# A change to a kernel

A Trainium2 kernel in Tile for eight cores. Each change is traced through the code before it is run; then its result is given, and at the end why.

## The reference

~~~python
import numpy as np
import jax
import jax.numpy as jnp
def _softmax(x, axis=-1):
    return jax.nn.softmax(x, axis=axis)
def _gelu(x):
    return jax.nn.gelu(x, approximate=True)
def _silu(x):
    return jax.nn.silu(x)
def _sigmoid(x):
    return jax.nn.sigmoid(x)
def _layernorm(x, axis=-1, eps=1e-05):
    m = jnp.mean(x, axis=axis, keepdims=True)
    v = jnp.var(x, axis=axis, keepdims=True)
    return (x - m) / jnp.sqrt(v + eps)
def _scatter_add(tgt, idx, src, axis=0):
    return tgt.at[idx].add(src)
def _segment_sum(src, seg, n):
    return jax.ops.segment_sum(src, seg, n)
kernel_name = 'mk_flamingo_gated_d1_seqx_r2_960585'
def setup_float32(seed: int=0):
    np.random.seed(seed)
    _w = jnp.asarray
    def _rec_inputs():
        import jax
        import jax.numpy as jnp
        _rk = jax.random.key(0)
        x = 0.0003765 + 1 * jax.random.normal(jax.random.fold_in(_rk, 1), (8, 512, 1024), jnp.float32)
        _lenS = 512 - jax.random.randint(jax.random.fold_in(_rk, 7), (8,), 0, max(1, 512 // 4) + 1, jnp.int32)
        _lenS2 = 512 - jax.random.randint(jax.random.fold_in(_rk, 8), (8,), 0, max(1, 512 // 4) + 1, jnp.int32)
        _ctx_2048P = jax.random.normal(jax.random.fold_in(_rk, 11), (8, 16, 1024), jnp.float32)
        _ctx_2048c = jax.random.dirichlet(jax.random.fold_in(_rk, 511), 0.3 * jnp.ones((16,), jnp.float32), (8, 512))
        _ctx_2048t = jnp.einsum('bsk,bkd->bsd', _ctx_2048c, _ctx_2048P)
        _ctx_2048t = _ctx_2048t * jax.lax.rsqrt(jnp.mean(jnp.square(_ctx_2048t)) + 1e-12) * 0.953939
        ctx_2048 = -0.000292821 + 1.00034 * (_ctx_2048t + 0.3 * jax.random.normal(jax.random.fold_in(_rk, 611), (8, 512, 1024), jnp.float32))
        _g = jax.random.normal(jax.random.fold_in(_rk, 9001), (2, 1), jnp.float32)
        _g = jnp.sign(_g) * jnp.maximum(jnp.abs(_g), 1.0) + (_g == 0) * 1.0
        g_xattn = _g[0]
        g_ffn = _g[1]
        return (x, ctx_2048, g_xattn, g_ffn)
    x, ctx_2048, g_xattn, g_ffn = _rec_inputs()
    def _L0_xattn_setup():
        import jax, jax.numpy as jnp
        import numpy as np
        key = jax.random.key(0)
        k1, k2, k3, k4, k5 = jax.random.split(key, 5)
        B, D_MODEL, L = (2, 512, 1024)
        HEAD_DIM = 8
        H = D_MODEL // HEAD_DIM
        return {'k': jax.random.normal(k1, (B, D_MODEL, L), dtype=jnp.float32), 'v': jax.random.normal(k2, (B, D_MODEL, L), dtype=jnp.float32), 'q': jax.random.normal(k3, (B, D_MODEL, L), dtype=jnp.float32), 'ssm_kernel': jax.random.normal(k4, (H, L), dtype=jnp.float32), 'D': jax.random.normal(k5, (H,), dtype=jnp.float32), 'head_dim': HEAD_DIM}
    _L0_xattn_all = _L0_xattn_setup()
    _L0_xattn_in = {k: v for k, v in _L0_xattn_all.items() if k in ('ssm_kernel', 'D')}
    del _L0_xattn_all
    def _L0_ffn_setup():
        import jax, jax.numpy as jnp
        import numpy as np
        B, S, H = (4, 1024, 1024)
        E = 8
        F = H // E
        TOPK = 2
        LORA_R = 16
        LORA_SCALE = 1.0
        key = jax.random.key(0)
        ks = jax.random.split(key, 7)
        x = jax.random.normal(ks[0], (B, S, H), dtype=jnp.float32)
        G = jax.random.normal(ks[1], (H, E), dtype=jnp.float32)
        gate_w = jax.random.normal(ks[2], (E, F, H), dtype=jnp.float32) * np.float32(np.sqrt(2.0 / H))
        up_w = jax.random.normal(ks[3], (E, F, H), dtype=jnp.float32) * np.float32(np.sqrt(2.0 / H))
        down_w = jax.random.normal(ks[4], (E, H, F), dtype=jnp.float32) * np.float32(np.sqrt(2.0 / F))
        lora_A = jax.random.normal(ks[5], (E, LORA_R, H), dtype=jnp.float32) * np.float32(np.sqrt(2.0 / H))
        lora_B = jax.random.normal(ks[6], (E, H, LORA_R), dtype=jnp.float32) * np.float32(np.sqrt(2.0 / LORA_R))
        return {'x': x, 'G': G, 'gate_w': gate_w, 'up_w': up_w, 'down_w': down_w, 'lora_A': lora_A, 'lora_B': lora_B}
    _L0_ffn_all = _L0_ffn_setup()
    _L0_ffn_in = {k: v for k, v in _L0_ffn_all.items() if k in ('G', 'gate_w', 'up_w', 'down_w', 'lora_A', 'lora_B')}
    del _L0_ffn_all
    return {'x': x, 'ctx_2048': ctx_2048, 'g_xattn': g_xattn, 'g_ffn': g_ffn, 'L0_xattn_ssm_kernel': _L0_xattn_in['ssm_kernel'], 'L0_xattn_D': _L0_xattn_in['D'], 'L0_ffn_G': _L0_ffn_in['G'], 'L0_ffn_gate_w': _L0_ffn_in['gate_w'], 'L0_ffn_up_w': _L0_ffn_in['up_w'], 'L0_ffn_down_w': _L0_ffn_in['down_w'], 'L0_ffn_lora_A': _L0_ffn_in['lora_A'], 'L0_ffn_lora_B': _L0_ffn_in['lora_B']}
def reference_float32(x, ctx_2048, g_xattn, g_ffn, L0_xattn_ssm_kernel, L0_xattn_D, L0_ffn_G, L0_ffn_gate_w, L0_ffn_up_w, L0_ffn_down_w, L0_ffn_lora_A, L0_ffn_lora_B):
    import jax
    import jax.numpy as jnp
    def _L0_xattn_ref(k, v, q, ssm_kernel, D, head_dim):
        import jax, jax.numpy as jnp
        import numpy as np
        B, HD, L = k.shape
        H = HD // head_dim
        fft_size = 2 * L
        k_ = k.reshape(B, H, head_dim, L)
        v_ = v.reshape(B, H, head_dim, L)
        q_ = q.reshape(B, H, head_dim, L)
        kv = jnp.einsum('bhil,bhjl->bijhl', k_, v_)
        kv_f = jnp.fft.rfft(kv, n=fft_size)
        kernel_f = jnp.fft.rfft(ssm_kernel, n=fft_size)
        y = jnp.fft.irfft(kv_f * kernel_f, n=fft_size)[..., :L]
        out = y + kv * D[None, None, None, :, None]
        out = jnp.einsum('bijhl,bhil->bjhl', out, q_)
        out = jnp.transpose(out, (0, 2, 1, 3)).reshape(B, H * head_dim, L)
        return out.astype(k.dtype)
    def _L0_ffn_ref(x, G, gate_w, up_w, down_w, lora_A, lora_B):
        import jax, jax.numpy as jnp
        import numpy as np
        B, S, H = (4, 1024, 1024)
        E = 8
        F = H // E
        TOPK = 2
        LORA_R = 16
        LORA_SCALE = 1.0
        scores = jax.nn.softmax(jnp.einsum('bsh,he->bse', x, G), axis=-1)
        value, indices = jax.lax.top_k(scores, TOPK)
        onehot = jax.nn.one_hot(indices, E, dtype=value.dtype)
        w = jnp.einsum('bsk,bske->bse', value, onehot)
        gate = jax.nn.silu(jnp.einsum('bsh,efh->bsef', x, gate_w))
        up = jnp.einsum('bsh,efh->bsef', x, up_w)
        gated = gate * up
        out = jnp.einsum('bsef,bse,ehf->bsh', gated, w, down_w)
        lr = jnp.einsum('bsh,erh->bser', x, lora_A)
        out = out + LORA_SCALE * jnp.einsum('bser,bse,ehr->bsh', lr, w, lora_B)
        return out
    x = x + jnp.tanh(g_xattn[0]) * _L0_xattn_ref(ctx_2048, ctx_2048, _layernorm(x, axis=-1), L0_xattn_ssm_kernel, L0_xattn_D, 8)
    x = x + jnp.tanh(g_ffn[0]) * _L0_ffn_ref(_layernorm(x, axis=-1), L0_ffn_G, L0_ffn_gate_w, L0_ffn_up_w, L0_ffn_down_w, L0_ffn_lora_A, L0_ffn_lora_B)
    return x
_drawn_inputs = setup_float32
def setup_float32(seed=0):
    import zlib
    import numpy as np
    out = dict(_drawn_inputs(seed))
    spreads = {}
    factors = {}
    for name, (base, spread) in spreads.items():
        noise = np.random.default_rng([zlib.crc32(name.encode()), seed]).standard_normal(out[name].shape)
        drawn = base * np.exp(spread * noise) if base else spread * noise
        out[name] = jnp.asarray(drawn.astype(out[name].dtype))
    for name, factor in factors.items():
        out[name] = (out[name] * factor).astype(out[name].dtype)
    return out
def setup_inputs():
    return {k: jnp.asarray(v).astype(jnp.bfloat16) for k, v in setup_float32(0).items()}
def reference(**inputs):
    out = reference_float32(**{k: v.astype(jnp.float32) for k, v in inputs.items()})
    return jax.tree.map(lambda v: v.astype(jnp.bfloat16), out)
~~~

## The kernel

This version passes the check below.

~~~python
from concourse import bass, mybir
import concourse.tile as tile
from concourse.libnrt import (
    PhysicalAddress,
    TRN2_NUM_CORES_PER_NODE,
    get_dma_mask_from_physical,
    logical_to_physical_core_id,
)
BF = mybir.dt.bfloat16
F32 = mybir.dt.float32
ALU = mybir.AluOpType
ACTF = mybir.ActivationFunctionType
NB = 8
L = 1024
NK = 8
HC = 8
E = 8
GROUP = [list(range(8))]
def input_shard_spec():
    shard = ("core_a", "core_b", "hbm")
    return {
        "x": (None, shard, None),
        "ctx_2048": (None, shard, None),
        "L0_xattn_ssm_kernel": (shard, None),
        "L0_xattn_D": (shard,),
    }
def V(t, off, *dims):
    b = t[:]
    return bass.AP(b.tensor, b.offset + off, [b.ap[0], *[list(d) for d in dims]])
def D_(t, off, *dims):
    b = t[tuple(slice(None) for _ in t.shape)]
    return bass.AP(b.tensor, b.offset + off, [list(d) for d in dims])
NARM = 4 * TRN2_NUM_CORES_PER_NODE
def chip(arm):
    first = arm.logical - arm.logical % 8
    return [logical_to_physical_core_id(first + r, arm.node_id_4 & 1, trn_type="TRN2") for r in range(8)]
def to_root(arm):
    root = chip(arm)[0]
    me = arm.pa.phys
    return arm.logical % 8, root, get_dma_mask_from_physical(me, root)
def kernel(tc: tile.TileContext, ins: dict, outs: list) -> None:
    nc = tc.nc
    x, ctx = ins["x"], ins["ctx_2048"]
    ssm, Dv = ins["L0_xattn_ssm_kernel"], ins["L0_xattn_D"]
    out = outs[0]
    pid = nc.sync.partition_id()
    order = [2, 3, 4, 5, 6, 7, 0, 1]
    from contextlib import ExitStack
    with ExitStack() as st:
        const = st.enter_context(tc.sbuf_pool(name="const", bufs=1))
        xin = st.enter_context(tc.sbuf_pool(name="xin", bufs=1))
        tp_ = st.enter_context(tc.sbuf_pool(name="toep", bufs=1))
        rows = st.enter_context(tc.sbuf_pool(name="rows", bufs=2))
        scr = st.enter_context(tc.sbuf_pool(name="scr", bufs=3))
        kvp = st.enter_context(tc.sbuf_pool(name="kvp", bufs=2))
        small = st.enter_context(tc.sbuf_pool(name="small", bufs=3))
        karp = st.enter_context(tc.sbuf_pool(name="karp", bufs=1))
        ffn = st.enter_context(tc.sbuf_pool(name="ffn", bufs=2))
        x1p = st.enter_context(tc.sbuf_pool(name="x1p", bufs=3))
        rec = st.enter_context(tc.sbuf_pool(name="rec", bufs=1))
        ps_y = st.enter_context(tc.psum_pool(name="ps_y", bufs=2))
        ps_m = st.enter_context(tc.psum_pool(name="ps_m", bufs=2))
        ps_f = st.enter_context(tc.psum_pool(name="ps_f", bufs=4))
        ident = const.tile([128, 128], BF, name="ident")
        nc.gpsimd.memset(ident[:], 1.0)
        nc.gpsimd.affine_select(out=ident[:], in_=ident[:], pattern=[[-1, 128]], base=0,
                                channel_multiplier=1, compare_op=ALU.is_equal, fill=0.0)
        flip = const.tile([128, 128], BF, name="flip")
        nc.gpsimd.memset(flip[:], 1.0)
        nc.gpsimd.affine_select(out=flip[:], in_=flip[:], pattern=[[1, 128]], base=-127,
                                channel_multiplier=1, compare_op=ALU.is_equal, fill=0.0)
        ones = const.tile([128, 128], BF, name="ones")
        nc.gpsimd.memset(ones[:], 1.0 / L)
        cst = const.tile([128, 2], F32, name="cst")
        nhalf, euler = cst[:, 0:1], V(cst, 1, [0, E])
        nc.gpsimd.memset(nhalf, -0.5)
        nc.gpsimd.memset(cst[:, 1:2], 2.718281828459045)
        pieces = [(0, 0, L), (1, 0, L), (2, 0, 512), (2, 512, 512)] + [(3, c, 256) for c in range(0, L, 256)]
        in_sbuf = (2, 3)
        halved = [(3, 0), (3, 768)]
        nsem = len(pieces) + len(halved)
        lands = {}
        for i, (t, c0, w) in enumerate(pieces):
            if t in in_sbuf:
                land = rec.tile([128, 8, w], BF, name=f"land{i}")
                lands[t, c0] = i, land, land[:, 1:8, :]
            else:
                land = nc.dram_tensor(f"land{i}", [8, 8, 16, w], BF)
                lands[t, c0] = i, land, land[:, :, :, :]
        xt, ct, tt, S = {}, {}, {}, {}
        def spd(dma):
            if "sp" in S:
                tc.add_manual_dep(dma.ins, S["sp"].name, mybir.DependencyInfo(
                    mybir.DependencyClass.NoSync, mybir.DependencyReason.DATA), reason="load order")
            S["sp"] = dma.ins
        def load_rows(t, which="cx"):
            a, b = order[2 * t], order[2 * t + 1]
            for (src, d, nm) in ((ctx, ct, "ct"), (x, xt, "xt")):
                if nm[0] not in which:
                    continue
                tl = xin.tile([128, L], BF, name=f"{nm}{t}")
                if b == a + 1:
                    spd(nc.sync.dma_start(out=tl[:], in_=src[:, 8 * a:8 * a + 16, :].rearrange("b s l -> s b l")))
                else:
                    spd(nc.sync.dma_start(out=tl[0:64, :], in_=src[:, 8 * a:8 * a + 8, :].rearrange("b s l -> s b l")))
                    spd(nc.sync.dma_start(out=tl[64:128, :], in_=src[:, 8 * b:8 * b + 8, :].rearrange("b s l -> s b l")))
                d[t] = tl
        def load_toep(h):
            T = tp_.tile([128, L], BF, name=f"T{h}")
            if h == order[0]:
                nc.scalar.dma_start(out=T[:], in_=D_(ssm, h * L - 127, [1, 128], [1, L]))
            elif h == order[1]:
                spd(nc.sync.dma_start(out=T[:], in_=D_(ssm, h * L - 127, [1, 128], [1, L])))
            elif h in order[6:]:
                nc.scalar.dma_start(out=T[:], in_=D_(hpad, h * (L + 128) + 1, [1, 128], [1, L]))
            else:
                spd(nc.sync.dma_start(out=T[:], in_=D_(hpad, h * (L + 128) + 1, [1, 128], [1, L])))
            tt[h] = T
        hpad = nc.dram_tensor("hpad", [HC, 128 + L], BF)
        def pad_kernels():
            z = scr.tile([128, L], BF, name="scr")
            zero = const.tile([HC, 128], BF, name="zero")
            d8 = const.tile([HC, 1], BF, name="d8")
            nc.gpsimd.memset(zero[:], 0.0)
            nc.gpsimd.dma_start(out=z[0:HC, :], in_=ssm[:, :])
            nc.gpsimd.dma_start(out=d8[:], in_=D_(Dv, 0, [1, HC], [1, 1]))
            S["z"] = z, zero, d8
        def store_pad():
            z, zero, d8 = S["z"]
            nc.gpsimd.tensor_tensor(z[0:HC, 0:1], z[0:HC, 0:1], d8[:], ALU.add)
            nc.gpsimd.dma_start(out=hpad[:, 0:128], in_=zero[:])
            nc.gpsimd.dma_start(out=hpad[:, 128:], in_=z[0:HC, :])
        def fix_toep(h):
            T = tt[h]
            nc.gpsimd.affine_select(out=T[:, 0:128], in_=T[:, 0:128], pattern=[[1, 128]], base=-127,
                                    channel_multiplier=1, compare_op=ALU.is_ge, fill=0.0)
            return nc.vector.scalar_tensor_tensor(out=T[:, 0:128], in0=flip[:], scalar=Dbc[:, h:h + 1],
                                                  in1=T[:, 0:128], op0=ALU.mult, op1=ALU.add)
        gv = const.tile([128, 2], BF, name="gv")
        Dbc = const.tile([128, HC], BF, name="Dbc")
        tg = const.tile([128, 2], F32, name="tg")
        load_toep(order[0])
        nc.scalar.activation(tg[:, 0:1], nhalf, ACTF.Silu)
        def load_consts():
            pad_kernels()
            spd(nc.sync.dma_start(out=gv[:, 0:1], in_=D_(ins["g_xattn"], 0, [0, 128], [1, 1])))
            spd(nc.sync.dma_start(out=gv[:, 1:2], in_=D_(ins["g_ffn"], 0, [0, 128], [1, 1])))
        Wg = const.tile([128, NK, E * 128], BF, name="Wg")
        Wu = const.tile([128, NK, E * 128], BF, name="Wu")
        Wx = const.tile([128, NK, 144], BF, name="Wx")
        Wd = const.tile([128, E + 1, L], BF, name="Wd")
        lbn, lbT = (V(lands[3, 768][1], L * j, [128, 8], [1, 128]) for j in range(2))
        gw = ins["L0_ffn_gate_w"][:, :, :].rearrange("e f h -> (e f) h")
        uw = ins["L0_ffn_up_w"][:, :, :].rearrange("e f h -> (e f) h")
        la = ins["L0_ffn_lora_A"][:, :, :].rearrange("e r h -> (e r) h")
        def load_wx():
            spd(nc.sync.dma_start(out=Wx[:, :, 128:136], in_=ins["L0_ffn_G"][:, :].rearrange("(k p) e -> p k e", p=128)))
            spd(nc.sync.dma_start_transpose(out=Wx[:, :, 0:128], in_=la))
        def load_w(W, w, hf):
            spd(nc.sync.dma_start_transpose(out=W[:, :, hf * 512:hf * 512 + 512], in_=w[hf * 512:hf * 512 + 512, :]))
        def load_wd(hf):
            dw = ins["L0_ffn_down_w"][4 * hf:4 * hf + 4, :, :].rearrange("e h f -> (e h) f")
            b = Wd[:, 4 * hf:4 * hf + 4, :].rearrange("p e h -> p (e h)").unsqueeze(1)
            spd(nc.sync.dma_start_transpose(out=b, in_=dw))
        def load_lora_b():
            spd(nc.sync.dma_start(out=lbn, in_=ins["L0_ffn_lora_B"][:, :, :].rearrange("e (p q) r -> p e (q r)", p=128)))
        def prep_lora_b():
            lb2 = scr.tile([128, 8, 128], BF, name="scr")
            land = lands[3, 768][1]
            nc.gpsimd.tensor_copy(V(lb2, 0, [16, 8], [128, 8], [1, 16]), V(land, 0, [128, 8], [16, 8], [1, 16]))
            spd(nc.sync.dma_start_transpose(out=lbT, in_=lb2[:].rearrange("p q r -> p (q r)")))
        def place_lora_b():
            nc.scalar.copy(V(Wd, E * L, [8, 128], [1, 8]), V(lands[3, 768][1], L, [1, 128], [128, 8]))
        def load_xT(t):
            xT = xin.tile([128, NK, 128], BF, name=f"xT{t}")
            spd(nc.sync.dma_start_transpose(out=xT[:], in_=xt[t][:]))
            S["xT", t] = xT
        def wrap_k(t, h, eng, b0=0, b1=NK):
            kT = S["k", t]
            eng.tensor_copy(kT[:, h, b0:b1, 64:96], kT[:, h, b0:b1, 0:32])
        def k_rev(t):
            cr = S["cr", t] = scr.tile([128, L], BF, name="scr")
            nc.gpsimd.tensor_copy(V(cr, 0, [128, NK], [1, 128]), V(ct[t], 127, [128, NK], [-1, 128]))
        def k_rev0(h, b0, b1):
            if "cr0" not in S:
                S["cr0"] = scr.tile([128, L], BF, name="scr")
            o, i = (t[64 * h:64 * h + 64, :] for t in (S["cr0"], ct[0]))
            (nc.scalar.copy if h else nc.vector.tensor_copy)(
                bass.AP(o.tensor, o.offset + b0 * 128, [o.ap[0], [128, b1 - b0], [1, 128]]),
                bass.AP(i.tensor, i.offset + b0 * 128 + 127, [i.ap[0], [128, b1 - b0], [-1, 128]]))
        def k_T0(h, *cuts):
            if h == 0:
                S["k", 0] = rows.tile([128, 2, NK, 96], BF, name="kT")
            kT = S["k", 0]
            r = slice(64 * h, 64 * h + 64)
            ps = ps_m.tile([128, NK, 64], BF, name="m")
            for b0, b1 in cuts:
                for k in range(b0, b1):
                    nc.tensor.transpose(ps[:, k, :], S["cr0"][r, k * 128:(k + 1) * 128], ident[r, r])
                nc.scalar.copy(kT[:, h, b0:b1, 0:64], ps[:, b0:b1, :])
                if b1 < NK:
                    warm_pe(2)
        def k_T(t):
            kT = S["k", t] = rows.tile([128, 2, NK, 96], BF, name="kT")
            cr = S["cr", t]
            if t < 2:
                ps = ps_m.tile([128, NK, 128], BF, name="m")
                for k in range(NK):
                    nc.tensor.transpose(ps[:, k, :], cr[:, k * 128:(k + 1) * 128], ident[:])
                for h in range(2):
                    nc.scalar.copy(kT[:, h, :, 0:64], ps[:, :, h * 64:h * 64 + 64])
            else:
                for h in range(2):
                    spd(nc.sync.dma_start_transpose(out=kT[:, h, :, 0:64], in_=cr[h * 64:h * 64 + 64, :]))
        def k_wrap(t):
            for h in range(2):
                wrap_k(t, h, nc.gpsimd)
        def q_stats(t):
            xs = xt[t]
            stt = small.tile([128, 2, 6], F32, name="bst")
            mv = small.tile([128, 2], F32, name="mv")
            rs = small.tile([128, 1], F32, name="rs")
            for c in range(2):
                nc.vector.bn_stats(stt[:, c, :], xs[:, c * 512:(c + 1) * 512])
            nc.vector.bn_aggr(mv[:], stt[:])
            nc.gpsimd.tensor_scalar(rs[:], mv[:, 1:2], 1e-5, None, ALU.add)
            nc.gpsimd.tensor_tensor(rs[:], rs[:], nhalf, ALU.pow)
            nc.gpsimd.tensor_tensor(rs[:], rs[:], tg[:, 0:1], ALU.mult)
            S["st", t] = mv, rs
        def q_norm(t):
            mv, rs = S["st", t]
            qn = scr.tile([128, L], BF, name="scr")
            nc.vector.tensor_scalar(qn[:], xt[t][:], mv[:, 0:1], rs[:], ALU.subtract, ALU.mult)
            S["qn", t] = qn
        def q_sum(t):
            qn = S["qn", t] = scr.tile([128, L], BF, name="scr")
            sums = S["sums", t] = small.tile([128, 4], F32, name="sums")
            nc.scalar.activation(qn[:], xt[t][:], ACTF.Copy, accum_out=sums[:, 0:1])
            nc.gpsimd.tensor_scalar(sums[:, 1:2], sums[:, 0:1], -1.0 / L, None, ALU.mult)
        def q_var(t):
            qn, sums = S["qn", t], S["sums", t]
            nc.scalar.activation(qn[:], xt[t][:], ACTF.Square, bias=sums[:, 1:2], accum_out=sums[:, 2:3])
        def q_rstd(t):
            sums = S["sums", t]
            rs = sums[:, 3:4]
            nc.gpsimd.tensor_scalar(rs, sums[:, 2:3], 1.0 / L, 1e-5, ALU.mult, ALU.add)
            nc.gpsimd.tensor_tensor(rs, rs, nhalf, ALU.pow)
            nc.gpsimd.tensor_tensor(rs, rs, tg[:, 0:1], ALU.mult)
            nc.gpsimd.tensor_tensor(sums[:, 1:2], sums[:, 1:2], rs, ALU.mult)
        def q_scale(t):
            sums = S["sums", t]
            nc.scalar.activation(S["qn", t][:], xt[t][:], ACTF.Identity, bias=sums[:, 1:2], scale=sums[:, 3:4])
        def q_T(t):
            qn = S["qn", t]
            qe = rows.tile([128, 2, NK, 128], BF, name="qe")
            if t < 2:
                ps2 = ps_m.tile([128, NK, 128], BF, name="m")
                for k in range(NK):
                    nc.tensor.transpose(ps2[:, k, :], qn[:, k * 128:(k + 1) * 128], ident[:])
            for h in range(2):
                if t < 2:
                    nc.scalar.copy(qe[:, h, :, 32:96], ps2[:, :, h * 64:h * 64 + 64])
                else:
                    spd(nc.sync.dma_start_transpose(out=qe[:, h, :, 32:96], in_=qn[h * 64:h * 64 + 64, :]))
            x1T = x1p.tile([128, NK, 128], BF, name="x1T")
            S["row", t] = qe, x1T
        def q_wrap(t):
            qe = S["row", t][0]
            for h in range(2):
                nc.gpsimd.tensor_copy(qe[:, h, :, 8:32], qe[:, h, :, 72:96])
                S["wrap", t] = nc.gpsimd.tensor_copy(qe[:, h, :, 96:128], qe[:, h, :, 32:64]).ins
        def kvm(i, b0=0, b1=NK):
            t, hh = divmod(i, 2)
            kT = S["k", t]
            if b0 == 0:
                S["kv", i] = kvp.tile([128, NK, 288], BF, name="kv")
            kv = S["kv", i]
            ko = hh * NK * 96 + b0 * 96
            n = b1 - b0
            nc.vector.tensor_tensor(V(kv, b0 * 288, [288, n], [64, 4], [1, 64]),
                                    V(kT, ko, [96, n], [0, 4], [1, 64]),
                                    V(kT, ko, [96, n], [8, 4], [1, 64]), ALU.mult)
            if b1 == NK:
                ko = hh * NK * 96
                nc.vector.tensor_tensor(V(kv, 256, [288, NK], [1, 32]),
                                        V(kT, ko, [96, NK], [1, 32]),
                                        V(kT, ko + 32, [96, NK], [1, 32]), ALU.mult)
        def kar_T(i):
            T = tt[order[i]]
            S["TS", i] = V(tt[order[i - 4]], 0, [128, 5], [1, 128])
            t3 = T[:].rearrange("p (d c) -> p d c", c=128)
            nc.gpsimd.tensor_tensor(S["TS", i], t3[:, 1:6, :], t3[:, 3:8, :], ALU.add)
        def kar_u(i, eng):
            kv = S["kv", i]
            ud = S["ud", i] = V(tt[order[0 if i < 7 else 4]], i % 2 * 512, [256, 2], [1, 256])
            eng.tensor_tensor(ud, kv[:, 0:2, 0:256], kv[:, 2:4, 0:256], ALU.subtract)
        def conv(i, mid={}):
            T = tt[order[i]]
            kv = S["kv", i]
            ye = kvp.tile([128, NK, 4, 88], BF, name="ye")
            y4 = kvp.tile([128, NK, 32], BF, name="y4")
            S["y", i] = ye, y4
            kar = ("ud", i) in S
            def blk(d):
                return T[:, d * 128:(d + 1) * 128]
            def main(p):
                return V(ye, 2 * p * 352 + 24, [352, 2], [88, 4], [1, 64])
            def tail(p, src):
                nc.scalar.copy(V(ye, 2 * p * 352 + 88, [352, 2], [88, 3], [1, 24]), src)
            def done(p):
                return V(ye, 2 * p * 352 + 24 + 88 + 40, [352, 2], [88, 3], [1, 24])
            def by_groups(b):
                return V(b, 0, [256, 2], [64, 4], [1, 64])
            def last_four():
                b4 = ps_m.tile([128, NK, 32], F32, name="m")
                for d in range(NK):
                    nc.tensor.matmul(b4[:, d:NK, :], blk(d), kv[:, 0:NK - d, 256:288],
                                     start=d == 0, stop=d == NK - 1)
                nc.scalar.copy(y4[:], b4[:])
            def pair(yb, W, src, j, start=False, stop=False):
                lo, md, hi = W
                nc.tensor.matmul(yb[:], md, src[:, j:j + 2, 0:256], start=start, stop=False)
                if lo is not None:
                    nc.tensor.matmul(yb[:, 0, :], lo, src[:, j + 1, 0:256], start=False, stop=False)
                nc.tensor.matmul(yb[:, 1, :], hi, src[:, j, 0:256], start=False, stop=stop)
            for p in range(2 if kar else 4):
                yb = ps_y.tile([128, 2, 256], F32, name="y")
                for d in range(2 * p + 2):
                    if d <= 2 * p:
                        nc.tensor.matmul(yb[:], blk(d), kv[:, 2 * p - d:2 * p - d + 2, 0:256],
                                         start=d == 0, stop=False)
                    else:
                        nc.tensor.matmul(yb[:, 1, :], blk(d), kv[:, 0, 0:256], start=False, stop=True)
                nc.scalar.copy(main(p), by_groups(yb))
                tail(p, V(yb, 64 + 40, [256, 2], [64, 3], [1, 24]) if p or not kar else done(p))
                if p in mid:
                    mid[p]()
            if kar:
                ud, TS = S["ud", i], S["TS", i]
                yp = ps_y.tile([128, 2, 256], F32, name="y")
                pair(yp, [blk(3), blk(4), blk(5)], ud, 0, start=True, stop=True)
                P = karp.tile([128, 2, 256], BF, name="P")
                nc.scalar.copy(P[:], yp[:])
                last_four()
                y2 = ps_y.tile([128, 2, 256], F32, name="y")
                pair(y2, [None, blk(0), blk(1)], kv, 4, start=True)
                pair(y2, [TS[:, j, :] for j in (0, 1, 2)], kv, 2, stop=True)
                if 2 in mid:
                    mid[2]()
                y3 = ps_y.tile([128, 2, 256], F32, name="y")
                pair(y3, [None, blk(0), blk(1)], kv, 6, start=True)
                pair(y3, [blk(1), blk(2), blk(3)], kv, 4)
                pair(y3, [TS[:, j, :] for j in (2, 3, 4)], kv, 0, stop=True)
                def evict():
                    for p, yb, op in ((2, y2, ALU.add), (3, y3, ALU.subtract)):
                        nc.vector.tensor_tensor(main(p), by_groups(yb), by_groups(P), op)
                        tail(p, done(p))
                S["evict", i] = evict
            else:
                last_four()
        def conv_evict(i):
            S["evict", i]()
        def prod_y4(i, eng):
            t, hh = divmod(i, 2)
            qe = S["row", t][0]
            ye, y4 = S["y", i]
            Z = S["w", i] = kvp.tile([128, NK, 8, 64], BF, name="Z")
            eng.tensor_tensor(V(Z, 256, [512, NK], [32, 2], [1, 32]),
                              V(y4, 0, [32, NK], [0, 2], [1, 32]),
                              V(qe, hh * NK * 128 + 64, [128, NK], [32, 2], [1, 32]), ALU.mult)
        def prod_mul(i):
            t, hh = divmod(i, 2)
            qe = S["row", t][0]
            ye, y4 = S["y", i]
            qo = hh * NK * 128
            if ("w", i) not in S:
                prod_y4(i, nc.vector)
            Z = S["w", i]
            nc.vector.tensor_tensor(V(Z, 0, [512, NK], [64, 4], [1, 64]),
                                    V(ye, 24, [352, NK], [88, 4], [1, 64]),
                                    V(qe, qo + 32, [128, NK], [8, 4], [1, 64]), ALU.mult)
            nc.vector.tensor_tensor(V(Z, 320, [512, NK], [64, 3], [1, 64]),
                                    V(ye, 88 + 16, [352, NK], [80, 3], [1, 64]),
                                    V(qe, qo + 24, [128, NK], [-8, 3], [1, 64]), ALU.mult)
        def prod_sum(i):
            prod_sum1(i)
            prod_sum2(i)
        def prod_sum1(i):
            Z = S["w", i]
            nc.vector.tensor_tensor(V(Z, 0, [512, NK], [1, 256]), V(Z, 0, [512, NK], [1, 256]),
                                    V(Z, 256, [512, NK], [1, 256]), ALU.add)
        def prod_sum2(i):
            Z = S["w", i]
            nc.vector.tensor_tensor(V(Z, 256, [512, NK], [1, 128]), V(Z, 0, [512, NK], [1, 128]),
                                    V(Z, 128, [512, NK], [1, 128]), ALU.add)
            nc.vector.tensor_tensor(Z[:, :, 6, :], Z[:, :, 4, :], Z[:, :, 5, :], ALU.add)
            t, hh = divmod(i, 2)
            x1T = S["row", t][1]
            nc.vector.tensor_tensor(x1T[:, :, hh * 64:hh * 64 + 64], S["xT", t][:, :, hh * 64:hh * 64 + 64],
                                    S["w", i][:, :, 6, :], ALU.add)
        def prod(i):
            prod_mul(i)
            prod_sum(i)
        def ffn_pre(t):
            x1T = S["row", t][1]
            pre = S["pre", t] = scr.tile([128, L], BF, name="scr")
            nc.gpsimd.tensor_tensor(pre[:, 0:512], V(x1T, 0, [1, 512]), V(x1T, 512, [1, 512]), ALU.add)
            nc.gpsimd.tensor_tensor(pre[:, 512:768], pre[:, 0:256], pre[:, 256:512], ALU.add)
            nc.gpsimd.tensor_tensor(pre[:, 768:896], pre[:, 512:640], pre[:, 640:768], ALU.add)
        def ffn_mean(t):
            x1T = S["row", t][1]
            mean = ps_m.tile([128, 128], F32, name="m")
            nc.tensor.matmul(mean[:], ones[:], S["pre", t][:, 768:896], start=True, stop=True)
            xc = ffn.tile([128, NK, 128], BF, name="xc")
            nc.vector.tensor_tensor(xc[:], x1T[:], V(mean, 0, [0, NK], [1, 128]), ALU.subtract)
            S["xc", t] = xc
        def ffn_sq(t):
            sq = scr.tile([128, NK, 128], BF, name="scr")
            nc.scalar.activation(sq[:], S["xc", t][:], ACTF.Square)
            S["sq", t] = sq
        def ffn_ms(t):
            xc, sq = S["xc", t], S["sq", t]
            ms = ps_m.tile([128, 137], F32, name="m")
            for k in range(NK):
                nc.tensor.matmul(ms[:, 136:137], sq[:, k, :], ones[:, 0:1], start=k == 0, stop=k == NK - 1)
            for k in range(NK):
                nc.tensor.matmul(ms[:, 0:136], xc[:, k, :], Wx[:, k, 0:136], start=k == 0, stop=k == NK - 1)
            rstd = small.tile([128, 1], F32, name="rstd")
            nc.vector.tensor_scalar(rstd[:], ms[:, 136:137], 1e-5, None, ALU.add)
            nc.gpsimd.tensor_tensor(rstd[:], rstd[:], nhalf, ALU.pow)
            S["rstd", t] = ms, rstd
        def ffn_exp(t):
            ms, rstd = S["rstd", t]
            lg = small.tile([128, E], F32, name="lg")
            nc.vector.tensor_scalar(lg[:], ms[:, 128:136], rstd[:], None, ALU.mult)
            m8 = small.tile([128, 8], F32, name="m8")
            nc.vector.max(m8[:], lg[:])
            nc.vector.tensor_scalar(lg[:], lg[:], m8[:, 0:1], None, ALU.subtract)
            ex = small.tile([128, E], F32, name="ex")
            nc.gpsimd.tensor_tensor(ex[:], euler, lg[:], ALU.pow)
            S["ms", t] = ms, rstd, m8, ex
        def ffn_wr(t):
            ms, rstd, m8, ex = S["ms", t]
            sm = small.tile([128, 1], F32, name="sm")
            nc.vector.reduce_sum(sm[:], ex[:], axis=mybir.AxisListType.X)
            nc.vector.max(m8[:], ex[:])
            nc.vector.memset(m8[:, 2:8], -1.0)
            wr = small.tile([128, E], F32, name="wr")
            nc.vector.match_replace(wr[:], m8[:], ex[:], 0.0)
            nc.vector.tensor_tensor(wr[:], ex[:], wr[:], ALU.subtract)
            nc.vector.reciprocal(sm[:], sm[:])
            nc.vector.tensor_scalar(sm[:], sm[:], rstd[:], tg[:, 1:2], ALU.mult, ALU.mult)
            nc.vector.tensor_scalar(wr[:], wr[:], sm[:], None, ALU.mult)
            S["ffn", t] = S["row", t][1], S["xc", t], ms, rstd, wr
        def slot(e):
            return 4 if e == E else e + (e > 3)
        def ffn_gu(t, e0, n, between=None, now=True):
            xc = S["xc", t]
            if e0 == 0:
                gd = ffn.tile([128, (E + 1) * 128], BF, name="gd")
                gT = ffn.tile([128, E + 1, 128], BF, name="gT")
                S["g", t] = S["row", t][1], gd, gT
            w = n * 128
            g = ps_f.tile([128, w], F32, name="f")
            u = ps_f.tile([128, w], F32, name="f")
            for k in range(NK):
                nc.tensor.matmul(g[:], xc[:, k, :], Wg[:, k, e0 * 128:e0 * 128 + w],
                                 start=k == 0, stop=k == NK - 1)
            if between:
                between()
            for k in range(NK):
                nc.tensor.matmul(u[:], xc[:, k, :], Wu[:, k, e0 * 128:e0 * 128 + w],
                                 start=k == 0, stop=k == NK - 1)
            S["gu", t, e0] = g, u
            if now:
                ffn_gd(t, e0, n)
        def ffn_gd(t, e0, n):
            x1T, xc, ms, rstd, wr = S["ffn", t]
            x1T, gd, gT = S["g", t]
            g, u = S["gu", t, e0]
            w = n * 128
            if e0 == 0:
                nc.vector.tensor_tensor(V(gd, slot(E) * 128, [16, 8], [1, 16]), V(ms, 0, [16, 8], [1, 16]),
                                        V(wr, 0, [1, 8], [0, 16]), ALU.mult)
            sg = ffn.tile([128, w], BF, name="sg")
            nc.scalar.activation(sg[:], g[:], ACTF.Silu, scale=rstd[:])
            for e in range(n):
                nc.vector.tensor_scalar(sg[:, e * 128:(e + 1) * 128], sg[:, e * 128:(e + 1) * 128],
                                        wr[:, e0 + e:e0 + e + 1], None, ALU.mult)
            nc.vector.tensor_tensor(gd[:, slot(e0) * 128:slot(e0) * 128 + w], u[:], sg[:], ALU.mult)
        def ffn_tp(t, es):
            x1T, gd, gT = S["g", t]
            s0, n = slot(es[0]), len(es)
            if t == 0:
                spd(nc.sync.dma_start_transpose(out=gT[:, s0:s0 + n, :], in_=gd[:, s0 * 128:(s0 + n) * 128]))
                return
            gp = (ps_m if t == 3 else ps_f).tile([128, 5, 128], BF, name="m" if t == 3 else "f")
            for j in range(n):
                nc.tensor.transpose(gp[:, j, :], gd[:, (s0 + j) * 128:(s0 + j + 1) * 128], ident[:])
            nc.scalar.copy(gT[:, s0:s0 + n, :], gp[:, 0:n, :])
        def ffn_o(t, c0, w, es=(0, 1, 2, 3, E, 4, 5, 6, 7), o=None):
            x1T, gd, gT = S["g", t]
            if o is None:
                o = ps_f.tile([128, w], F32, name="f")
                for k in range(w // 128 if t == 3 else 0):
                    nc.tensor.matmul(o[:, k * 128:(k + 1) * 128], x1T[:, c0 // 128 + k, :], ident[:],
                                     start=k == 0, stop=False)
            for e in es:
                nc.tensor.matmul(o[:], gT[:, slot(e), :], Wd[:, e, c0:c0 + w],
                                 start=e == 0 and t < 3, stop=e == 7)
            return o
        def x1_rows(t):
            x1T = S["row", t][1]
            spd(nc.sync.dma_start_transpose(out=xt[t][:].rearrange("p (k l) -> p k l", k=NK),
                                            in_=x1T[:].rearrange("p k s -> p (k s)")))
        def ffn_out(t, c0, w, o, eng):
            dst = lands[t, c0][1][:, 0, :] if t in in_sbuf else ct[t][:, c0:c0 + w]
            if eng == nc.gpsimd:
                nc.scalar.copy(dst, o[:])
                eng.tensor_tensor(dst, dst, xt[t][:, c0:c0 + w], ALU.add)
            elif eng == nc.scalar:
                eng.copy(dst, o[:])
            elif t == 3:
                eng.tensor_copy(dst, o[:])
            else:
                eng.tensor_tensor(dst, o[:], xt[t][:, c0:c0 + w], ALU.add)
            if t in in_sbuf:
                send(t, dst, c0, w)
        def send(t, ob, c0, w):
            slot, land, dest = lands[t, c0]
            parts = [(slot, 0, 128)]
            if (t, c0) in halved:
                parts = [(slot, 0, 64), (len(pieces) + halved.index((t, c0)), 64, 128)]
            if "cc" not in S:
                S["cc"] = st.enter_context(tc.collective(
                    replica_groups=GROUP, shared_outs=[d for _, _, d in lands.values()], sems=nsem + 1))
                for sig in S["cc"].barrier_signals:
                    tc.add_manual_dep(sig, S["gate"].name, mybir.DependencyInfo(
                        mybir.DependencyClass.NoSync, mybir.DependencyReason.DATA), reason="after the last transpose")
            cc = S["cc"]
            own = 1 if t in in_sbuf else 0
            for arm in tc.SwitchCoreId([mybir.EngineType.Pool], n=NARM):
                me, root, mask = to_root(arm)
                pa = PhysicalAddress.from_phys(root)
                for sem, p0, p1 in parts if me >= own else ():
                    to = land[p0:p1, me, :] if t in in_sbuf else land[:, me, :, :].rearrange("b s l -> s b l")
                    cc.remote_dma(to, ob[p0:p1, :], remote_sem=cc.sems[sem], pid=pa.pnc, routing_id=pa.rid,
                                  dma_engine_mask=mask, local_sem=cc.sems[nsem] if t == 3 else None)
                if t == 3 and c0 + w == L and me >= own:
                    mine = [lands[k][1][:, 0, :] for k in lands if k[0] == 3]
                    sent = len(mine) + sum(k[0] == 3 for k in halved)
                    cc.wait_inc(cc.sems[nsem], sent * bin(mask).count("1"),
                                acquire_for_writing=mine, block_collective=True)
                if me == 0:
                    total = sum(bin(get_dma_mask_from_physical(q, root)).count("1") for q in chip(arm)[own:])
                    for sem, p0, p1 in parts:
                        cc.wait_inc(cc.sems[sem], total, acquire=[land[p0:p1, 1:8, :] if t in in_sbuf else dest])
            s0 = order[2 * t] * 8
            if t in in_sbuf:
                for _, p0, p1 in parts:
                    nc.sync.dma_start(out=D_(out, (s0 + p0 // 8) * L + c0, [L, (p1 - p0) // 8], [64 * L, 64], [1, w]),
                                      in_=land[p0:p1, :, :], cond=pid == 0)
            else:
                for q in range(2):
                    nc.sync.dma_start(
                        out=out[4 * q:4 * q + 4, :, c0:c0 + w].rearrange("b (r s) l -> (b r) s l", r=8)[:, s0:s0 + 16, :],
                        in_=land[4 * q:4 * q + 4, :, :, :].rearrange("b r s l -> (b r) s l"), cond=pid == 0)
        ct[0] = xin.tile([128, L], BF, name="ct0")
        for j in range(2):
            h = order[j]
            spd(nc.sync.dma_start(out=ct[0][64 * j:64 * j + 64, :], in_=ctx[:, 8 * h:8 * h + 8, :].rearrange("b s l -> s b l")))
        spd(nc.sync.dma_start(out=Dbc[:], in_=D_(Dv, 0, [0, 128], [1, HC])))
        load_rows(0, "x")
        load_toep(order[1])
        load_consts()
        load_rows(1)
        wsrc = Wd[:, E, 0:256]
        nc.vector.memset(wsrc, 1.0)
        def warm_pe(n):
            sink = ps_f.tile([128, 512], F32, name="f")
            for _ in range(n):
                nc.tensor.matmul(sink[:, 0:256], wsrc[:, 0:128], wsrc, start=True, stop=True)
        PE, DVE, POOL, ACT = (mybir.EngineType.PE, mybir.EngineType.DVE, mybir.EngineType.Pool,
                              mybir.EngineType.Activation)
        early, late = (0, 1, 2, 3, E), (4, 5, 6, 7)
        with tc.manual_schedule(engines={PE, DVE, POOL, ACT}):
            warm_pe(11)
            k_rev0(0, 0, 2)
            k_rev0(0, 2, NK)
            k_T0(0, (0, 2), (2, NK))
            wrap_k(0, 0, nc.vector, 0, 2)
            fix_toep(order[0])
            kvm(0, 0, 2)
            wrap_k(0, 0, nc.vector, 2, NK)
            kvm(0, 2, 4)
            kvm(0, 4, NK)
            k_rev0(1, 0, NK)
            warm_pe(3)
            nc.scalar.activation(tg[:], gv[:], ACTF.Tanh)
            fix_toep(order[1])
            store_pad()
            load_xT(0)
            load_rows(2)
            load_wx()
            load_toep(order[2])
            load_toep(order[3])
            k_rev(1)
            conv(0, {1: lambda: k_T0(1, (0, NK)), 2: lambda: k_T(1)})
            q_stats(0)
            wrap_k(0, 1, nc.vector)
            kvm(1)
            q_norm(0)
            k_wrap(1)
            q_stats(1)
            kvm(2)
            load_lora_b()
            load_w(Wg, gw, 0)
            load_xT(1)
            q_norm(1)
            conv(1, {0: lambda: q_T(0), 2: lambda: q_T(1)})
            q_wrap(0)
            prod_y4(0, nc.gpsimd)
            prod(0)
            q_wrap(1)
            k_rev(2)
            prod_y4(1, nc.gpsimd)
            load_w(Wu, uw, 0)
            k_T(2)
            k_wrap(2)
            kvm(3)
            conv(2)
            load_toep(order[4])
            load_toep(order[5])
            load_rows(3)
            prod(1)
            kvm(4)
            load_w(Wg, gw, 1)
            prep_lora_b()
            ffn_pre(0)
            conv(3)
            prod_y4(2, nc.gpsimd)
            prod_mul(2)
            load_xT(2)
            load_w(Wu, uw, 1)
            k_rev(3)
            prod_y4(3, nc.gpsimd)
            kar_T(5)
            conv(4, {0: lambda: ffn_mean(0), 2: lambda: ffn_sq(0)})
            prod_sum(2)
            q_sum(2)
            kvm(5)
            ffn_ms(0)
            q_var(2)
            load_wd(0)
            q_rstd(2)
            ffn_exp(0)
            prod_mul(3)
            prod_sum1(3)
            ffn_wr(0)
            ffn_gu(0, 0, 4)
            prod_sum2(3)
            q_scale(2)
            q_T(2)
            place_lora_b()
            load_toep(order[6])
            load_toep(order[7])
            kar_u(5, nc.gpsimd)
            q_wrap(2)
            ffn_tp(0, early)
            load_wd(1)
            ffn_gu(0, 4, 4)
            q_sum(3)
            ffn_pre(1)
            prod_y4(4, nc.gpsimd)
            ffn_tp(0, late)
            conv(5)
            q_var(3)
            prod_mul(4)
            ffn_mean(1)
            ffn_sq(1)
            q_rstd(3)
            q_scale(3)
            kar_T(6)
            k_T(3)
            k_wrap(3)
            q_T(3)
            load_xT(3)
            x1_rows(0)
            x1_rows(1)
            o0 = ffn_o(0, 0, 512, early)
            prod_sum(4)
            conv_evict(5)
            o1 = ffn_o(0, 512, 512, early)
            ffn_gu(1, 0, 4, lambda: (ffn_ms(1), ffn_o(0, 0, 512, late, o0), ffn_o(0, 512, 512, late, o1)), now=False)
            kar_T(7)
            kvm(6)
            kar_u(6, nc.gpsimd)
            ffn_exp(1)
            prod_y4(5, nc.gpsimd)
            prod_mul(5)
            kvm(7)
            q_wrap(3)
            kar_u(7, nc.gpsimd)
            prod_sum(5)
            x1_rows(2)
            ffn_wr(1)
            ffn_pre(2)
            ffn_out(0, 0, 512, o0, nc.gpsimd)
            ffn_out(0, 512, 512, o1, nc.gpsimd)
            S["gate"] = nc.gpsimd.tensor_tensor(S["sums", 3][:, 0:1], xt[2][:, 0:1], S["xT", 3][:, 0, 0:1], ALU.add).ins
        with tc.manual_schedule(engines={PE, DVE}):
            send(0, ct[0][:], 0, L)
            ffn_gd(1, 0, 4)
            conv(6)
            ffn_gu(1, 4, 4, lambda: ffn_mean(2), now=False)
            conv_evict(6)
            ffn_sq(2)
            ffn_gd(1, 4, 4)
            prod_mul(6)
            prod_sum1(6)
            conv(7, {2: lambda: (ffn_ms(2), ffn_tp(1, early))})
            prod_sum2(6)
            ffn_exp(2)
            conv_evict(7)
            prod_mul(7)
            ffn_wr(2)
            prod_sum(7)
            ffn_pre(3)
            ffn_tp(1, late)
            for hf in range(2):
                ffn_out(1, hf * 512, 512, ffn_o(1, hf * 512, 512), nc.gpsimd)
            send(1, ct[1][:], 0, L)
            ffn_gu(2, 0, 4)
            ffn_gu(2, 4, 4, lambda: ffn_tp(2, early))
            ffn_mean(3)
            ffn_sq(3)
            o0 = ffn_o(2, 0, 512, early)
            ffn_tp(2, late)
            o1 = ffn_o(2, 512, 512, early)
            ffn_out(2, 0, 512, ffn_o(2, 0, 512, late, o0), nc.vector)
            ffn_ms(3)
            ffn_exp(3)
            ffn_wr(3)
            ffn_out(2, 512, 512, ffn_o(2, 512, 512, late, o1), nc.vector)
            ffn_gu(3, 0, 4)
            ffn_gu(3, 4, 2)
            ffn_tp(3, early)
            ffn_gu(3, 6, 2, lambda: ffn_tp(3, (4, 5)))
            o0 = ffn_o(3, 0, 256, (*early, 4, 5))
            ffn_tp(3, (6, 7))
            o1 = ffn_o(3, 256, 256, (0, 1, 2))
            ffn_out(3, 0, 256, ffn_o(3, 0, 256, (6, 7), o0), nc.scalar)
            ffn_out(3, 256, 256, ffn_o(3, 256, 256, (3, E, 4, 5, 6, 7), o1), nc.vector)
            ffn_out(3, 512, 256, ffn_o(3, 512, 256), nc.scalar)
            ffn_out(3, 768, 256, ffn_o(3, 768, 256), nc.vector)
~~~

## The check

Each version is built for the chip and then run in the instruction-level simulator with its race detector on. The run must end, and the outputs must be finite and agree with the reference within bounds. A version can fail by a data race, a semaphore race, a deadlock, NaN or inf, wrong values, a read of memory that it has not written, or a refusal by the build. The simulator fills memory that was never written with NaN and refuses most reads of bytes that still belong to an earlier tile. Tile gives a tile its slot at its first write; tiles of one tag take their slots in the order in which the code first writes them, while other ready work may be reordered; a deadlock over slots is found when the kernel is built.

## Change 1, to the kernel above

~~~diff
--- before.py
+++ after.py
@@ -292,7 +292,7 @@
             nc.gpsimd.tensor_tensor(S["TS", i], t3[:, 1:6, :], t3[:, 3:8, :], ALU.add)
         def kar_u(i, eng):
             kv = S["kv", i]
-            ud = S["ud", i] = V(tt[order[0 if i < 7 else 4]], i % 2 * 512, [256, 2], [1, 256])
+            ud = S["ud", i] = V(tt[order[{4: 2, 5: 0, 6: 0, 7: 4}[i]]], i % 2 * 512, [256, 2], [1, 256])
             eng.tensor_tensor(ud, kv[:, 0:2, 0:256], kv[:, 2:4, 0:256], ALU.subtract)
         def conv(i, mid={}):
             T = tt[order[i]]
@@ -634,6 +634,7 @@
             load_rows(3)
             prod(1)
             kvm(4)
+            kar_u(4, nc.vector)
             load_w(Wg, gw, 1)
             prep_lora_b()
             ffn_pre(0)
@@ -642,6 +643,7 @@
             prod_mul(2)
             load_xT(2)
             load_w(Wu, uw, 1)
+            kar_T(4)
             k_rev(3)
             prod_y4(3, nc.gpsimd)
             kar_T(5)
@@ -650,15 +652,15 @@
             q_sum(2)
             kvm(5)
             ffn_ms(0)
+            conv_evict(4)
             q_var(2)
             load_wd(0)
+            ffn_exp(0)
             q_rstd(2)
-            ffn_exp(0)
             prod_mul(3)
-            prod_sum1(3)
             ffn_wr(0)
             ffn_gu(0, 0, 4)
-            prod_sum2(3)
+            prod_sum(3)
             q_scale(2)
             q_T(2)
             place_lora_b()
@@ -681,6 +683,7 @@
             q_rstd(3)
             q_scale(3)
             kar_T(6)
+            kar_T(7)
             k_T(3)
             k_wrap(3)
             q_T(3)
@@ -692,7 +695,6 @@
             conv_evict(5)
             o1 = ffn_o(0, 512, 512, early)
             ffn_gu(1, 0, 4, lambda: (ffn_ms(1), ffn_o(0, 0, 512, late, o0), ffn_o(0, 512, 512, late, o1)), now=False)
-            kar_T(7)
             kvm(6)
             kar_u(6, nc.gpsimd)
             ffn_exp(1)
~~~

### Trace

1. Hunks in order.
 - `kar_u`: the home of `ud` becomes a table: 4→`order[2]`, 5→`order[0]`, 6→`order[0]`, 7→`order[4]`. The offset is still `i % 2 * 512`.
 - New `kar_u(4, nc.vector)` after `kvm(4)`: reads kv4, writes 512 columns of the T of `order[2]`.
 - New `kar_T(4)` on Pool after `prod_mul(2)`: reads the T of `order[4]`, writes 640 columns of the T of `order[0]`.
 - New `conv_evict(4)` after `ffn_ms(0)`: reads y2, y3 (tag y) and P, writes ye4. `ffn_exp(0)` moves ahead of `q_rstd(2)`. `prod_sum(3)` moves whole behind `ffn_gu(0, 0, 4)`.
 - `kar_T(7)` moves up, behind `kar_T(6)`.

2. Table values. For 5, 6 and 7 the old expression gave 0, 0, 4, and the table gives the same. Only i = 4 is new: offset 0, columns 0..511 of T2 (Tn meaning the T of `order[n]`). Closed.

3. Does ud4 destroy T2 too early? `conv(2)` is the reader of T2 and is written before `kvm(4)` and `kar_u(4, nc.vector)`. kv has 2 buffers, so kv4 takes the slot of kv2 and already waits for `conv(2)`; Tile also tracks the write after read on T2. The next writer of T2 is `kar_T(6)`, columns 0..639, placed after `conv(5)` and hence after `conv(4)` has read ud4. Closed.

4. TS4 is `V(tt[order[0]], 0, [128, 5], [1, 128])`, columns 0..639 of T0. ud5 is columns 512..1023 of T0, so the two overlap in 512..639. Is TS4 overwritten before use? `conv(4)` reads it in the y2 and y3 pairs; `kar_u(5, nc.gpsimd)` is written after `conv(4)`, so Pool waits for those matmuls. ud6 (0..511 of T0) comes later still. T0 itself was last needed by `conv(0)`. The overlap closes on program order plus the tracked dependency.

5. Source of TS4: `load_toep(order[4])` is traced before `prod(1)`, and `kar_T(4)` after it, so T4 has a writer. `t3[:, 1:6, :]` and `t3[:, 3:8, :]` are five blocks each, matching the output. T4 is next overwritten by ud7 (columns 512..1023), after `conv(4)`. All three operands are SBUF bf16 on Pool; the Trainium skill's PSUM page bars GpSimd only from PSUM. `kar_u(4)` on VectorE has SBUF inputs from partition 0. Legal.

6. `conv(4)` now has `kar` true. The loop runs p = 0, 1, with `mid[0]` (`ffn_mean(0)`) run at p = 0; `mid[2]` (`ffn_sq(0)`) runs by `if 2 in mid` between y2 and y3. No callback is lost. The algebra: yp holds A·(u0−u1) with blocks 3,4,5; y2 has (TS)·u1 plus P, y3 has (TS)·u0 minus P. This is index-free in i, so blocks 4..7 come out as the direct sum does. One more head gets bf16-rounded sums; heads 5, 6, 7 already carry that error, so the bound is unlikely to move much.

7. Slots of tag y (2): p0→0, p1→1, yp→0, y2→1, y3→0. yp is freed by the copy into P before y3. y2 and y3 stay held until `conv_evict(4)`, and the next y tile is in `conv(5)`, which is written later. P (karp, 1 buffer) is next written in `conv(5)`, after the evict reads it. Closed.

8. Tag m (2): mean0, b4, ms0, with mean0 freed by the xc subtraction on DVE. The order is the same as in the earlier non-Karatsuba path. Tag ye: ye4 takes ye2's slot, freed by `prod_mul(2)`, which precedes `conv(4)`. y4 likewise by `prod_y4(2)` and the products. Closed.

9. Can the engine orders form a cycle? DVE: xc0, `prod_sum(2)`, kvm5, rstd (waits PE ms0, which waits sq0 on ACT), evict4. ACT: P, y4, sq0, `q_sum(2)`, tails of evict4 (wait DVE), `q_var(2)`. sq0 lies ahead of the tails, so the chain PE→DVE→ACT is acyclic. Pool: pow of rstd, pow of ex (waits DVE lg after evict4), then `q_rstd(2)` (waits `q_var`). No earlier item waits for a later one.

10. Is ye4 whole before use? `main(2)`, `main(3)` and their tails are written in evict4; `prod_mul(4)` reads ye after `conv(5)`. `prod_y4(4)` reads only y4, from `last_four()`. Closed.

11. `prod_sum(3)` late: Z3 was filled by `prod_mul(3)`; its x1T half is read by `ffn_pre(1)`, which is later. Z5 would reuse Z3 only in `prod_y4(5)`. Closed.

12. `kar_T(7)` earlier: T7 is loaded before `kar_u(5)`; its target T3 (0..639) was last read by `conv(3)`. Nothing else uses T3 afterwards. The Pool wait is on a load already issued. Closed.

13. Nothing fails. The riskiest access is TS4 sharing columns 512..639 of T0 with ud5; `kar_u(5, nc.gpsimd)` standing after `conv(4)` closes it. The forecast is a pass, with some remaining doubt over rounding and slot order.

Verdict before the run: it passes the check (chance of passing: 88 in 100).

### Result

The version passed the check.

## Why change 1 passed

A near version gave wrong values:

~~~text
AssertionError: relative error 2.901195e-01 > 2e-2
assert 0.2901195467177638 < 0.02
~~~

From that version to this one:

~~~diff
--- before.py
+++ after.py
@@ -293,5 +293,5 @@
         def kar_u(i, eng):
             kv = S["kv", i]
-            ud = S["ud", i] = V(tt[order[{4: 1, 5: 0, 6: 0, 7: 4}[i]]], i % 2 * 512, [256, 2], [1, 256])
+            ud = S["ud", i] = V(tt[order[{4: 2, 5: 0, 6: 0, 7: 4}[i]]], i % 2 * 512, [256, 2], [1, 256])
             eng.tensor_tensor(ud, kv[:, 0:2, 0:256], kv[:, 2:4, 0:256], ALU.subtract)
         def conv(i, mid={}):
~~~

The risk is where `ud4` lives until `conv(4)` reads it. `kar_u(4, nc.vector)` stores `ud4` in columns 0 to 511 of a spent Toeplitz tile. With `4: 2` that is the tile of `order[2]`, last read as a kernel by `conv(2)`, which is written earlier. Its next writer is `kar_T(6)`, written after `conv(5)`. So `pair(yp, [blk(3), blk(4), blk(5)], ud, 0, start=True, stop=True)` in `conv(4)` finds the differences intact.

The near version had `4: 1`. `kar_T(5)` puts its sums into `V(tt[order[i - 4]], 0, [128, 5], [1, 128])`, which is columns 0 to 639 of the tile of `order[1]`. It is written after `kar_u(4, nc.vector)` and before `conv(4)`. The sums therefore replace all 512 columns of `ud4`; yp multiplies finite wrong numbers, and P carries them into output blocks 4 to 7 of that channel.

The message gives only the relative error 0.29; the overwrite is read from the code, and the one differing line pins it. The rule comes from the code: a value kept in a reused tile must be read before the next writer of its columns in program order. Tile's dependency tracking orders the two writes and the read after them, so reading the overwritten values is no race.

On a chip. No chip run of this version is shown, and a pass in the simulator leaves that open.

The trace in hindsight. Step 3 decided it: it named `kar_T(6)` as the next writer of the tile of `order[2]`, after `conv(4)`. Step 13 ranked the `TS4`/`ud5` overlap as riskiest; the near run shows the choice of tile for `ud4` breaking.

False words:
- Step 8, "y4 likewise by prod_y4(2) and the products": only `prod_y4` reads y4.
- Step 10, "prod_y4(4) reads only y4": it also reads `qe`.
- Step 11, "Z3 was filled by prod_mul(3)": `prod_y4(3, nc.gpsimd)` fills its slice 4.
- Step 12, "Nothing else uses T3 afterwards": `conv(7)` reads `TS7` there.

None of these changes the outcome. The result settles the doubts left open in step 13 on rounding and slot order, for the simulator.

To carry over. When a change parks a temporary in a spent tile that other helpers also reuse, list every later writer of that tile, with its column range, and check that none is written between the temporary's store and its last read.
